# Reordering the tail of each slot (second FFN matmul, quantised transposes, maxima, residuals) and re-placing the quantised transposes in PSUM

A Trainium2 kernel in raw Bass, reviewed for correctness before it was run.

## The reference

~~~python
import numpy as np
import jax
import jax.numpy as jnp
def _softmax(x, axis=-1):
    return jax.nn.softmax(x, axis=axis)
def _gelu(x):
    return jax.nn.gelu(x, approximate=True)
def _silu(x):
    return jax.nn.silu(x)
def _sigmoid(x):
    return jax.nn.sigmoid(x)
def _layernorm(x, axis=-1, eps=1e-05):
    m = jnp.mean(x, axis=axis, keepdims=True)
    v = jnp.var(x, axis=axis, keepdims=True)
    return (x - m) / jnp.sqrt(v + eps)
def _scatter_add(tgt, idx, src, axis=0):
    return tgt.at[idx].add(src)
def _segment_sum(src, seg, n):
    return jax.ops.segment_sum(src, seg, n)
kernel_name = 'mk_xattn_ffn_d1_seqx_r2_6e580a'
def setup_inputs(seed: int=0):
    np.random.seed(seed)
    _w = jnp.asarray
    def _rec_inputs():
        import jax
        import jax.numpy as jnp
        _rk = jax.random.key(seed)
        x = -0.0002928 + 1 * jax.random.normal(jax.random.fold_in(_rk, 1), (4, 2048, 512), jnp.float32)
        _lenS = 2048 - jax.random.randint(jax.random.fold_in(_rk, 7), (4,), 0, max(1, 2048 // 4) + 1, jnp.int32)
        _lenS2 = 154 - jax.random.randint(jax.random.fold_in(_rk, 8), (4,), 0, max(1, 154 // 4) + 1, jnp.int32)
        _ctx_1024P = jax.random.normal(jax.random.fold_in(_rk, 11), (4, 16, 512), jnp.float32)
        _ctx_1024c = jax.random.dirichlet(jax.random.fold_in(_rk, 511), 0.3 * jnp.ones((16,), jnp.float32), (4, 154))
        _ctx_1024t = jnp.einsum('bsk,bkd->bsd', _ctx_1024c, _ctx_1024P)
        _ctx_1024t = _ctx_1024t * jax.lax.rsqrt(jnp.mean(jnp.square(_ctx_1024t)) + 1e-12) * 0.953939
        ctx_1024 = -1.39393e-06 + 0.999914 * (_ctx_1024t + 0.3 * jax.random.normal(jax.random.fold_in(_rk, 611), (4, 154, 512), jnp.float32))
        return (x, ctx_1024)
    x, ctx_1024 = _rec_inputs()
    def _L0_xattn_setup():
        import jax, jax.numpy as jnp
        import numpy as np
        import math
        D_MODEL = 512
        N_HEADS = 16
        key = jax.random.key(seed)
        ks = jax.random.split(key, 11)
        N, L, S = (2, 1024, 1024)
        d = D_MODEL
        s = 1.0 / math.sqrt(d)
        return {'queries': jax.random.normal(ks[0], (N, L, d), dtype=jnp.float32), 'keys': jax.random.normal(ks[1], (N, S, d), dtype=jnp.float32), 'values': jax.random.normal(ks[2], (N, S, d), dtype=jnp.float32), 'Wq': jax.random.normal(ks[3], (d, d), dtype=jnp.float32) * s, 'bq': jax.random.normal(ks[4], (d,), dtype=jnp.float32) * s, 'Wk': jax.random.normal(ks[5], (d, d), dtype=jnp.float32) * s, 'bk': jax.random.normal(ks[6], (d,), dtype=jnp.float32) * s, 'Wv': jax.random.normal(ks[7], (d, d), dtype=jnp.float32) * s, 'bv': jax.random.normal(ks[8], (d,), dtype=jnp.float32) * s, 'Wo': jax.random.normal(ks[9], (d, d), dtype=jnp.float32) * s, 'bo': jax.random.normal(ks[10], (d,), dtype=jnp.float32) * s}
    _L0_xattn_all = _L0_xattn_setup()
    _L0_xattn_in = {k: v for k, v in _L0_xattn_all.items() if k in ('Wq', 'bq', 'Wk', 'bk', 'Wv', 'bv', 'Wo', 'bo')}
    del _L0_xattn_all
    def _L0_ffn_setup():
        import jax, jax.numpy as jnp
        import numpy as np
        B, S, D_MODEL, D_HIDDEN = (4, 1024, 512, 2048)
        def act_quant(x):
            scale = 127.0 / jnp.clip(jnp.max(jnp.abs(x), axis=-1, keepdims=True), 1e-05)
            return jnp.clip(jnp.round(x * scale), -128, 127) / scale
        def weight_quant(w):
            scale = 1.0 / jnp.clip(jnp.mean(jnp.abs(w)), 1e-05)
            return jnp.clip(jnp.round(w * scale), -1, 1) / scale
        def bit_linear(x, w):
            xq = x + jax.lax.stop_gradient(act_quant(x) - x)
            wq = w + jax.lax.stop_gradient(weight_quant(w) - w)
            return jnp.einsum('bsd,hd->bsh', xq, wq)
        def depthwise_conv1d(x_bcl, w, b):
            y = jax.lax.conv_general_dilated(x_bcl, w, window_strides=(1,), padding=[(1, 1)], dimension_numbers=('NCH', 'OIH', 'NCH'), feature_group_count=x_bcl.shape[1])
            return y + b[None, :, None]
        key = jax.random.key(seed)
        ks = jax.random.split(key, 5)
        lim1 = 1.0 / np.sqrt(D_MODEL)
        lim2 = 1.0 / np.sqrt(D_HIDDEN)
        limc = 1.0 / np.sqrt(3.0)
        return {'x': jax.random.normal(ks[0], (B, S, D_MODEL), dtype=jnp.float32), 'w1': jax.random.uniform(ks[1], (D_HIDDEN, D_MODEL), jnp.float32, -lim1, lim1), 'conv_w': jax.random.uniform(ks[2], (D_HIDDEN, 1, 3), jnp.float32, -limc, limc), 'conv_b': jax.random.uniform(ks[3], (D_HIDDEN,), jnp.float32, -limc, limc), 'w2': jax.random.uniform(ks[4], (D_MODEL, D_HIDDEN), jnp.float32, -lim2, lim2)}
    _L0_ffn_all = _L0_ffn_setup()
    _L0_ffn_in = {k: v for k, v in _L0_ffn_all.items() if k in ('w1', 'conv_w', 'conv_b', 'w2')}
    del _L0_ffn_all
    return {'x': x, 'ctx_1024': ctx_1024, 'L0_xattn_Wq': _L0_xattn_in['Wq'], 'L0_xattn_bq': _L0_xattn_in['bq'], 'L0_xattn_Wk': _L0_xattn_in['Wk'], 'L0_xattn_bk': _L0_xattn_in['bk'], 'L0_xattn_Wv': _L0_xattn_in['Wv'], 'L0_xattn_bv': _L0_xattn_in['bv'], 'L0_xattn_Wo': _L0_xattn_in['Wo'], 'L0_xattn_bo': _L0_xattn_in['bo'], 'L0_ffn_w1': _L0_ffn_in['w1'], 'L0_ffn_conv_w': _L0_ffn_in['conv_w'], 'L0_ffn_conv_b': _L0_ffn_in['conv_b'], 'L0_ffn_w2': _L0_ffn_in['w2']}
def reference(x, ctx_1024, L0_xattn_Wq, L0_xattn_bq, L0_xattn_Wk, L0_xattn_bk, L0_xattn_Wv, L0_xattn_bv, L0_xattn_Wo, L0_xattn_bo, L0_ffn_w1, L0_ffn_conv_w, L0_ffn_conv_b, L0_ffn_w2):
    import jax
    import jax.numpy as jnp
    def _L0_xattn_ref(queries, keys, values, Wq, bq, Wk, bk, Wv, bv, Wo, bo):
        import jax, jax.numpy as jnp
        import numpy as np
        import math
        D_MODEL = 512
        N_HEADS = 16
        N, L, _ = queries.shape
        S = keys.shape[1]
        H = N_HEADS
        q = (queries @ Wq.T + bq).reshape(N, L, H, -1)
        k = (keys @ Wk.T + bk).reshape(N, S, H, -1)
        v = (values @ Wv.T + bv).reshape(N, S, H, -1)
        D = k.shape[-1]
        sm = jnp.einsum('nlhd,nshd->nlhs', q, k) / math.sqrt(D)
        causal_mask = jnp.triu(jnp.ones((L, S), dtype=bool), k=1)
        sm = jnp.where(causal_mask[None, :, None, :], -jnp.inf, sm)
        sm = jax.nn.softmax(sm, axis=-1)
        attn = jnp.einsum('nlhs,nshd->nlhd', sm, v)
        new_values = attn.reshape(N, L, H * D)
        return new_values @ Wo.T + bo
    def _L0_ffn_ref(x, w1, conv_w, conv_b, w2):
        import jax, jax.numpy as jnp
        import numpy as np
        B, S, D_MODEL, D_HIDDEN = (4, 1024, 512, 2048)
        def act_quant(x):
            scale = 127.0 / jnp.clip(jnp.max(jnp.abs(x), axis=-1, keepdims=True), 1e-05)
            return jnp.clip(jnp.round(x * scale), -128, 127) / scale
        def weight_quant(w):
            scale = 1.0 / jnp.clip(jnp.mean(jnp.abs(w)), 1e-05)
            return jnp.clip(jnp.round(w * scale), -1, 1) / scale
        def bit_linear(x, w):
            xq = x + jax.lax.stop_gradient(act_quant(x) - x)
            wq = w + jax.lax.stop_gradient(weight_quant(w) - w)
            return jnp.einsum('bsd,hd->bsh', xq, wq)
        def depthwise_conv1d(x_bcl, w, b):
            y = jax.lax.conv_general_dilated(x_bcl, w, window_strides=(1,), padding=[(1, 1)], dimension_numbers=('NCH', 'OIH', 'NCH'), feature_group_count=x_bcl.shape[1])
            return y + b[None, :, None]
        h = bit_linear(x, w1)
        h = depthwise_conv1d(h.transpose(0, 2, 1), conv_w, conv_b)
        h = h.transpose(0, 2, 1)
        h = jax.nn.silu(h)
        return bit_linear(h, w2)
    x = x + _L0_xattn_ref(_layernorm(x, axis=-1), ctx_1024, ctx_1024, L0_xattn_Wq, L0_xattn_bq, L0_xattn_Wk, L0_xattn_bk, L0_xattn_Wv, L0_xattn_bv, L0_xattn_Wo, L0_xattn_bo)
    x = x + _L0_ffn_ref(_layernorm(x, axis=-1), L0_ffn_w1, L0_ffn_conv_w, L0_ffn_conv_b, L0_ffn_w2)
    return x
_drawn_inputs = setup_inputs
def setup_inputs(seed=0):
    import zlib
    import numpy as np
    out = dict(_drawn_inputs(seed))
    spreads = {}
    factors = {'L0_xattn_bq': 6.479, 'L0_xattn_bk': 8.0}
    for name, (base, spread) in spreads.items():
        noise = np.random.default_rng([zlib.crc32(name.encode()), seed]).standard_normal(out[name].shape)
        drawn = base * np.exp(spread * noise) if base else spread * noise
        out[name] = jnp.asarray(drawn.astype(out[name].dtype))
    for name, factor in factors.items():
        out[name] = (out[name] * factor).astype(out[name].dtype)
    return out
~~~

## The kernel before

This version passed the check below.

Parts that the change does not touch are left out, as marked.

~~~python
from contextlib import ExitStack
import concourse.bass as bass
from concourse import mybir
ALU = mybir.AluOpType
ACT = mybir.ActivationFunctionType
AX = mybir.AxisListType
F32 = mybir.dt.float32
F16 = mybir.dt.float16
F8 = mybir.dt.float8e4
P = 128
HALF = 1536.0
ROUND = 1.5 * 2.0 ** 23
WS = 256.0
MASKED = -60000.0
EPS = 1e-5
QMAX = 127.0
def build(nc, x, ctx_in, Wq, bq, Wk, bk, Wv, bv, Wo, bo, w1, conv_w, conv_b, w2, out):
    NBATCH, L, D = x.shape
    S = ctx_in.shape[1]
    CH = w1.shape[0]
    HD = 32
    NG = D // P
    J = P // HD
    H = NG * J
    KT = D // P
    CT = CH // P
    TB = 512
    TT = TB // P
    BPB = L // TB
    NB = NBATCH * BPB
    S0, S1 = P, S - P
    SK = NBATCH * S
    SA = S0 + HD
    PAIR = 2 * S
    CG = CT // 4
    NS = NG * (J + 1)
    assert D == 512 and S0 < S <= SA and BPB == 4 and CG == 4 and TT == 4
    xf = x.rearrange("b l d -> (b l) d")
    of = out.rearrange("b l d -> (b l) d")
    kh_d = nc.dram_tensor("kh_scratch", (P, NG, SK), F16).ap()
    kl_d = nc.dram_tensor("kl_scratch", (P, NG, SK), F16).ap()
    v_d = nc.dram_tensor("v_scratch", (SK, D), F32).ap()
    def at(t, per, k):
        return t * per + k
    with ExitStack() as ctx:
        def sb(name, shape, dt):
            return ctx.enter_context(nc.sbuf_tensor(name, shape, dt))
        def sem(name):
            return ctx.enter_context(nc.semaphore(name))
# ... lines 50 to 80 left out
        pexp = sb("pexp", [P, 3, TB], F32)
        osb = sb("osb", [P, NG, TB], F32)
        xqT = sb("xqT", [P, 2, KT, TB], F16)
        srow = sb("srow", [P, 2, TB], F32)
        h = sb("h", [P, CT, TB], F32)
# ... lines 86 to 94 left out
        st1 = sb("st1", [P, TT, 6], F32)
        mv1 = sb("mv1", [P, TT, 2], F32)
        nw1 = sb("nw1", [P, 4, TT], F32)
        nb1 = sb("nb1", [P, TT], F32)
        st2 = sb("st2", [P, TT, 6], F32)
        mv2 = sb("mv2", [P, TT, 2], F32)
        nw2 = sb("nw2", [P, 4, TT], F32)
        qm1 = sb("qm1", [P, 4, TT], F32)
        qm2 = sb("qm2", [P, 4, TT], F32)
        tick = sb("tick", [P, 1], F32)
        s2 = sb("s2", [P, TT], F32)
        negm = sb("negm", [P, TT, H], F16)
        negmT = sb("negmT", [H, TB], F16)
        ps = ctx.enter_context(nc.psum_tensor("ps", [P, 8, 512], F32))
        A = [ps[:, i, :] for i in range(6)]
        F = [ps[:, 6 + i, :] for i in range(2)]
        def halves(bank, n):
            return bank.bitcast(F16)[:, 0:n]
        def hq(c):
            return h[:, c, :].bitcast(F16)[:, 0:2 * TB:2]
        def hlq(i):
            return osb[:, i, :].bitcast(F16)[:, 0:2 * D:2]
        def ah(k):
            return pexp[:].rearrange("p a t -> p (a t)").bitcast(F16)[:, k * TB:(k + 1) * TB]
        def al(k):
            return osb[:, k, :].bitcast(F16)[:, 0:2 * TB:2]
        stage = h[:].rearrange("p c t -> p (c t)")
        wnat = stage[:, 0:4 * KT * D].rearrange("p (w i k) -> p w i k", w=4, i=KT)
        w1nat = stage.rearrange("p (c k) -> p c k", k=D)
        w2nat = stage.rearrange("p (i c) -> p i c", c=CH)
        w1tern = stage.bitcast(F16)[:, 0:2 * CT * D:2].rearrange("p (c k) -> p c k", k=D)
        w2tern = stage.bitcast(F16)[:, 0:2 * CT * D:2].rearrange("p (i c) -> p i c", c=CH)
        qsv = qs[:].rearrange("p h t -> p (h t)")
        WkT = qsv[:, 0:2 * KT * D].rearrange("p (a k n) -> p a k n", a=2, k=KT)
        WvT = qsv[:, 2 * KT * D:4 * KT * D].rearrange("p (a k n) -> p a k n", a=2, k=KT)
        xrv = xr[:].rearrange("p a i d -> p (a i d)")
        ctxm = xrv[:, 0:NBATCH * D].rearrange("p (b d) -> p b d", b=NBATCH)
# ... lines 132 to 134 left out
        khl = xn[:].rearrange("p i d -> p (i d)").bitcast(F16)
        vsb = osb[:]
        V_AT = (0, 1, 2, 3, 0)
        const_ok = sem("const_ok")
# ... lines 139 to 171 left out
        sq_ok = sem("sq_ok")
        mx_ok = sem("mx_ok")
        mt_ok = sem("mt_ok")
        mtc = sem("mtc")
# ... lines 176 to 186 left out
        x2_ok = sem("x2_ok")
        ln2 = sem("ln2")
        pw2 = sem("pw2")
        xq_ok = sem("xq_ok")
        dgs_ok = sem("dgs_ok")
        xqt_ok = sem("xqt_ok")
        xqc = sem("xqc")
        sr_ok = sem("sr_ok")
        src = sem("src")
# ... lines 196 to 200 left out
        c1_ok = sem("c1_ok")
        c2_ok = sem("c2_ok")
        c2m_ok = sem("c2m_ok")
        c2p_ok = sem("c2p_ok")
        si_ok = sem("si_ok")
        pm_ok = sem("pm_ok")
        pmt_ok = sem("pmt_ok")
        fm = sem("fm")
        r2_ok = sem("r2_ok")
        r2c = sem("r2c")
        u_ok = sem("u_ok")
        v_ok = sem("v_ok")
        hq_ok = sem("hq_ok")
        y_ok = sem("y_ok")
        out_ok = sem("out_ok")
        stored = sem("stored")
        CONSTS = 17 + 3 + 2 + J + NG * (2 + J) + 1
        block = ctx.enter_context(nc.Block())
        SILUS = (range(0, 2), range(2, 4), range(4, 6), range(6, 8), range(8, 10), range(10, CT))
        LASTU = 11
        class Share:
            def __init__(self, pool, pool_last):
                self.tiles = {True: pool, False: pool_last}
            def pool(self, s):
                return self.tiles[not isinstance(s, int) or s < NB]
            def dve(self, s):
                return tuple(c for c in range(CT) if c not in self.pool(s))
            def done(self, s, c):
                of_slot = self.pool if c in self.pool(s) else self.dve
                here = of_slot(s).index(c) + 1
                if isinstance(s, int) and s >= NB:
                    return (NB - 2) * len(of_slot(0)) + (s - NB) * len(of_slot(s)) + here
                return at(s, len(of_slot(s)), here - 2 * len(of_slot(s)))
        TAP = Share((0, 1, 2, 3, 4, 5, 6, 8, 9, 10, 11, 12, 13), (0, 2, 4, 6, 8, 10, 12))
        SCALE = Share(tuple(range(0, CT, 2)), (2, 5, 8, 11, 14))
        def score_tiles(c):
            n = LASTU + 1
            return range(NS * c // n, NS * (c + 1) // n) if c < n else range(0)
        def slots(eng, slot):
            for s in range(-1, BPB - 1):
# ... lines 241 to 246 left out
        def s_is(s, n):
            return isinstance(s, int) and s == n
        def stages(s):
            if isinstance(s, int):
                return s + 1 < NB, 0 <= s < NB, 2 <= s
            return True, True, True
        @block.sync
        def _(sp):
# ... lines 255 to 259 left out
            for i, b in enumerate((bq, bo, bk, bv)):
                sp.dma_start(osb[0:1, i, :], b.rearrange("(a d) -> a d", a=1)).then_inc(brow_in, 16)
            with nc.allow_non_contiguous_dma("conv weights, once"):
                sp.dma_start(cw[:], conv_w.rearrange("(c p) o k -> p c (o k)", p=P)).then_inc(small_in, 16)
# ... lines 264 to 273 left out
            for k in range(NG):
# ... lines 275 to 278 left out
                if k == 0:
                    sp.wait_ge(su_tp, 2 * KT + 4 * KT)
                c = slice(k * CG, (k + 1) * CG)
                sp.dma_start(w1nat[:, c], w1.rearrange("(c p) k -> p c k", p=P)[:, c]).then_inc(w_nat, 16)
            sp.wait_ge(su_kvh, 2 * NG + 1)
# ... lines 284 to 305 left out
            def slot(s, m, b_static, b=None):
                do_q, do_a, do_f = stages(s)
                nxt = None
                if m == BPB - 1 and do_q:
                    nxt = b + 1 if b is not None else b_static + 1
                if do_q:
# ... lines 312 to 354 left out
        def _(pool):
# ... lines 356 to 364 left out
            gp.memset(maskt[:], 0.0).then_inc(const_ok, 1)
            gp.memset(negh[:], -HALF).then_inc(const_ok, 1)
            gp.memset(onesh[:], 1.0).then_inc(const_ok, 1)
            gp.memset(mhalf[:], -0.5).then_inc(const_ok, 1)
# ... lines 369 to 407 left out
            def slot(s, m, b_static, b=None):
# ... lines 409 to 419 left out
                if do_a:
                    for k in range(NG):
                        pool.wait_ge(ah_ok, at(s, NG, k + 1))
                        gp.tensor_tensor(al(k), osb[:, k, :], ah(k), ALU.subtract).then_inc(al_ok, 1)
                if do_f:
                    pool.wait_ge(r2c, at(s, 1, -1))
                    for c in SCALE.pool(s):
                        gp.tensor_tensor(h[:, c, :], h[:, c, :], r2[:], ALU.mult).then_inc(u_ok, 1)
                if do_a:
                    pool.wait_ge(ln2, at(s, 11, 3))
                    gp.tensor_tensor(nw2[:, 1, :], nw2[:, 0, :], mhalf[:], ALU.pow).then_inc(pw2, 1)
            slots(pool, slot)
        @block.tensor
        def _(pe):
            mm, tp = nc.tensor.matmul, nc.tensor.transpose
            pe.wait_ge(const_ok, CONSTS)
            def split_products(bank, terms, **kw):
                n = len(terms)
                for i, (a, b_) in enumerate(terms):
# ... lines 439 to 521 left out
            def slot(s, m, b_static, b=None):
# ... lines 523 to 527 left out
                def score(i):
                    gi, j = divmod(i, J + 1)
                    bank = A[i % 3]
                    if i < 3:
                        if i == 0:
                            pe.wait_ge(mx_ok, at(s, 16, 16))
                            pe.wait_ge(q_in, at(s, 192, 192))
                            pe.wait_ge(m_in, at(s, 16, 16))
# ... lines 536 to 555 left out
                def pv(i):
# ... lines 557 to 572 left out
                    r.then_inc(pv_ok, 1)
                def carry(bank):
                    mm(bank[:, 0:2], negh[:], onesh[:, 0:2], start=True, stop=True)
                def mm1_halo():
                    if ffn_before:
# ... lines 578 to 585 left out
                def mm1(c):
                    if c == 1:
                        pe.wait_ge(edge, at(s, 5, 4 - 10))
                    elif c >= 2:
                        pe.wait_ge(g_ok, at(s, 2 * CT, 2 * (c - 1) - 4 * CT))
                    elif ffn_before:
                        pe.wait_ge(out_ok, at(s, 4, 3 - 12))
                    if c or ffn_before:
                        carry(F[(c + 1) % 2])
                    for k in range(KT):
                        r = mm(F[(c + 1) % 2], w1T[:, k, c * P:(c + 1) * P], xqT[:, m % 2, k, :], start=k == 0, stop=k == KT - 1)
                    r.then_inc(h1_ok, 1)
                def turn_x(ks):
# ... lines 599 to 623 left out
                def project_out(i, k):
# ... lines 625 to 627 left out
                    if i >= 2 and k == 0:
                        pe.wait_ge(x2_ok, at(s, TT, i - 1))
                    bank = A[4 + i % 2]
                    for a, part in ((0, ah), (0, al), (1, ah)):
                        mm(bank, part(k)[:, i * P:(i + 1) * P], WoT[:, a, k, :], start=k == 0 and a == 0 and part is ah, stop=False)
                    if k == KT - 1:
                        mm(bank, onesh[0:2, 0:P], brow[:, 1, :], start=False, stop=True).then_inc(op_ok, 1)
                def query_scores(i, k):
                    mq = (m + 1) % BPB
# ... lines 637 to 642 left out
                    if n >= 2:
                        pe.wait_ge(mx_ok, at(s, 16, 16 + n - 1))
                    masked = mq == 0 and i < 2
                    for half in range(2):
                        bank = A[2 * (n % 2) + half][:, 0:PAIR]
                        r = mm(bank, qhl[:, 0, k, i * P:(i + 1) * P], kB[:, k, half * PAIR:(half + 1) * PAIR],
                               start=True, stop=not masked)
                        if masked:
                            r = mm(bank, identh[:], maskq[:, i].rearrange("p a s -> p (a s)"), start=False, stop=True)
                    r.then_inc(sq_ok, 1)
                def turn_maxima():
                    pe.wait_ge(mx_ok, at(s, 16, 32))
                    bank = halves(A[0], TB)
                    for i in range(TT):
                        r = tp(bank[0:H, i * P:(i + 1) * P], negm[:, i, :], identh[:])
                    r.then_inc(mt_ok, 1)
                def turn_xq():
                    for k in range(KT):
                        if k == 0:
                            pe.wait_ge(xq_ok, at(s, TT, TT))
                            if do_q:
                                pe.wait_ge(mx_ok, at(s, 16, 32))
                        bank = halves(A[2 + k], TB)
                        for i in range(TT):
                            r = tp(bank[:, i * P:(i + 1) * P], hlq(i)[:, k * P:(k + 1) * P], identh[:])
                        r.then_inc(xqt_ok, 1)
                    pe.wait_ge(dgs_ok, at(s, 1, 1))
                    for i in range(TT):
                        r = mm(A[1][:, i * P:(i + 1) * P], onesf[:], dgs[:, i, :], start=True, stop=True)
                    r.then_inc(sr_ok, 1)
                def turn_pm():
                    pe.wait_ge(pm_ok, at(s, 2, 2 - 4))
                    for i in range(TT):
                        for k in range(2):
                            r = tp(F[i // 2][:, (2 * (i % 2) + k) * P:(2 * (i % 2) + k + 1) * P], pm[:, k, i * P:(i + 1) * P], identf[:])
                    r.then_inc(pmt_ok, 1)
                def spread_scales():
                    pe.wait_ge(fm, at(s, 6, 6 - 12))
                    for i in range(TT):
                        r = mm(F[0][:, i * P:(i + 1) * P], onesf[:], dgr[:, i, :], start=True, stop=True)
                    r.then_inc(r2_ok, 1)
                def mm2(i, tiles=range(CT)):
                    bank = F[(i + 1) % 2]
                    if tiles[0] == 0:
                        if i == 0:
                            pe.wait_ge(hq_ok, at(s, CT, -CT))
                        if i >= 2:
                            pe.wait_ge(out_ok, at(s, 4, i - 1 - 8))
                        mm(bank, negh[0:1, :], csum2[:], start=True, stop=False)
                    for c in tiles:
                        r = mm(bank, hq(c)[:, i * P:(i + 1) * P], w2T[:, c, :], start=False, stop=c == CT - 1)
                    if tiles[-1] == CT - 1:
                        r.then_inc(y_ok, 1)
                for c in range(CT):
                    if do_f and c != LASTU + 2:
                        mm1(c)
                        if c == 0:
# ... lines 700 to 710 left out
                    if s_is(s, 1):
                        w_turn(1, c)
                        if c == CT - 1:
                            w_colsums(1)
                    if do_q and c == LASTU + 1:
                        turn_x(range(KT))
                    if do_a and c == LASTU + 1:
# ... lines 718 to 724 left out
                for k in range(NG):
                    if do_q:
                        project_q(k)
                    if do_a and k < 2:
                        spread_sums(2 * k)
                        spread_sums(2 * k + 1)
                for i in range(2):
                    if do_a:
                        for k in range(KT):
                            project_out(i, k)
                    if do_f:
                        if i == 0:
                            turn_pm()
                        else:
                            spread_scales()
                for i in range(TT):
                    for k in range(NG):
                        if do_q:
                            query_scores(i, k)
                        if do_a and i < 2:
                            project_out(i + 2, k)
                        if do_f and i >= 2:
                            mm2(0, range(2 * (NG * (i - 2) + k), 2 * (NG * (i - 2) + k) + 2))
                if do_q:
                    turn_maxima()
                if do_f:
                    mm2(1)
                    mm2(2)
                if do_a:
                    turn_xq()
                if do_f:
                    mm2(3)
            slot(-1, BPB - 1, -1)
            slot(0, 0, 0)
            slot(1, 1, 0)
            pe.wait_ge(w_step, 18)
            slot(2, 2, 0)
            with pe.Fori(0, NBATCH - 1) as b:
                for j in range(BPB):
                    slot(b * BPB + (BPB - 1 + j), (BPB - 1 + j) % BPB, None, b)
            for s in range(NB - 1, NB + 2):
                slot(s, s % BPB, s // BPB)
        @block.scalar
        def _(act):
            def copy(o, i, **kw):
                return nc.scalar.activation(o, i, ACT.Copy, **kw)
            n = 0
            for k in range(KT):
                for half in range(2):
                    act.wait_ge(su_tp, n + 1)
                    copy(ctxT[:, 0, k, half * PAIR:(half + 1) * PAIR], A[n % 2][:, 0:PAIR]).then_inc(su_hi, 1)
                    n += 1
            for WT in (WkT, WvT, WqT, WoT):
                for k in range(KT):
                    act.wait_ge(su_tp, n + 1)
                    copy(WT[:, 0, k, :], A[n % 2][:, :], scale=WS).then_inc(su_hi, 1)
                    n += 1
            n = 0
            for k in range(NG):
                for half in range(2):
# ... lines 785 to 787 left out
                    o = (k % 2) * 2 * SK + half * PAIR
                    copy(khl[:, o:o + PAIR], A[2 + n % 2][:, 0:PAIR], scale=HD ** -0.5 / WS).then_inc(su_kvh, 1)
                    n += 1
            for b_ in range(-1, NBATCH):
# ... lines 792 to 796 left out
                for rows in (slice(bb * HD, bb * HD + S1) for bb in range(NBATCH)) if b_ < 0 else (slice(0, P),):
                    r = copy(vsb[rows, V_AT[b_ + 1], :], A[2 + n % 2][rows, :], scale=1.0 / WS)
                r.then_inc(su_kvh, 1)
                n += 1
            act.wait_ge(small_in, 32)
            def slot(s, m, b_static, b=None):
                do_q, do_a, do_f = stages(s)
                def exp(i):
                    act.wait_ge(s_ok, at(s, NS, i + 1))
# ... lines 806 to 808 left out
                def o_copy(k):
                    act.wait_ge(pv_ok, at(s, NS, (J + 1) * (k + 1)))
                    if k == 0 and not (isinstance(s, int) and s == 0):
                        act.wait_ge(xqt_ok, at(s, KT, 0))
                    if k == 0 and isinstance(s, int) and s == 0:
                        for q in v_out:
                            act.wait_ge(q, 64)
                    copy(osb[:, k, :], A[3 + 2 * (k % 2)]).then_inc(o_ok, 1)
                def tap0(c):
                    act.wait_ge(g_ok, at(s, 2 * CT, 2 * (c + 1) - 4 * CT))
                    if c == 0:
                        if isinstance(s, int) and s == 2:
                            act.wait_ge(w_tp, 2 * CT)
                        else:
                            act.wait_ge(y_ok, at(s, TT, -2 * TT))
                    nc.scalar.activation(h[:, c, :], g[:, c % 4, 0:TB], ACT.Identity, bias=cb[:, c:c + 1],
                                         scale=cw[:, c, 0:1]).then_inc(c0_ok, 1)
                def silu(c):
                    act.wait_ge(c2p_ok if c in TAP.pool(s) else c2_ok, TAP.done(s, c))
                    nc.scalar.activation(h[:, c, :], h[:, c, :], ACT.Silu).then_inc(si_ok, 1)
                def r2_copy():
                    act.wait_ge(r2_ok, at(s, 1, -1))
                    copy(r2[:], F[0]).then_inc(r2c, 1)
                def rounded(c):
                    act.wait_ge(u_ok if c in SCALE.pool(s) else v_ok, SCALE.done(s, c))
                    copy(hq(c), h[:, c, :], bias=HALF).then_inc(hq_ok, 1)
                def normalise1():
                    act.wait_ge(ln1, at(s, 7, 14))
# ... lines 837 to 841 left out
                    for i in range(TT):
                        nc.scalar.activation(xn[:, i, :], xr[:, (m + 1) % 4, i, :], ACT.Identity, bias=nb1[:, i:i + 1],
                                             scale=nw1[:, 2, i:i + 1]).then_inc(xn_ok, 1)
                def x_high(k):
                    act.wait_ge(xt_ok, at(s, KT, KT + k + 1))
                    if k == 0 and do_a:
                        act.wait_ge(q_ok, at(s, NG, NG))
                    copy(hl[:, 0, k, :], A[k]).then_inc(xth, 1)
                def q_high(k):
                    act.wait_ge(q_ok, at(s, NG, NG + k + 1))
                    if k == 0 and do_a:
                        act.wait_ge(q_in, at(s, 192, 192))
                    copy(qhl[:, 0, k, :], A[k], scale=1.0 / WS).then_inc(qh_ok, 1)
                def at_high(k):
                    act.wait_ge(at_ok, at(s, NG, k + 1))
                    copy(ah(k), osb[:, k, :]).then_inc(ah_ok, 1)
                for c in range(CT + 1):
                    if do_a:
                        for i in score_tiles(c):
                            exp(i)
                            if i % (J + 1) == 3 and i > J:
                                o_copy(i // (J + 1) - 1)
                    if do_f and c >= 1:
                        tap0(c - 1)
                    if do_q and c == 9:
                        normalise1()
                    if do_q and c == LASTU + 1:
                        for k in range(KT):
                            x_high(k)
                    if do_a and c == LASTU + 1:
                        o_copy(NG - 1)
                    if do_f and do_a and c > LASTU:
                        for k in SILUS[c - LASTU - 1]:
                            silu(k)
                    if do_f and not do_a and c >= 4:
                        silu(c - 4)
                if do_a:
                    at_high(0)
                    at_high(1)
                if do_f:
                    for k in SILUS[CT - LASTU] if do_a else range(CT - 3, CT):
                        silu(k)
                if do_a:
                    at_high(2)
                    at_high(3)
                if do_q:
                    for k in range(NG):
                        q_high(k)
                if do_f:
                    r2_copy()
                    for c in range(CT):
                        rounded(c)
                if do_q:
                    act.wait_ge(mt_ok, at(s, 1, 2))
                    if do_a:
                        act.wait_ge(m_in, at(s, 16, 16))
                    copy(negmT[:], halves(A[0], TB)[0:H, :]).then_inc(mtc, 1)
                if do_a:
                    act.wait_ge(ln2, at(s, 11, 11))
                    for i in range(TT):
                        nc.scalar.activation(hlq(i), osb[:, i, :], ACT.Copy, bias=HALF, scale=qm1[:, 3, i:i + 1]).then_inc(xq_ok, 1)
                    for k in range(KT):
                        act.wait_ge(xqt_ok, at(s, KT, k + 1))
                        copy(xqT[:, m % 2, k, :], halves(A[2 + k], TB)).then_inc(xqc, 1)
                    act.wait_ge(sr_ok, at(s, 1, 1))
                    copy(srow[:, m % 2, :], A[1]).then_inc(src, 1)
            slots(act, slot)
        @block.vector
        def _(dve):
            ve = nc.vector
            dve.wait_ge(const_ok, CONSTS)
            dve.wait_ge(brow_in, 64)
            bl = pm[0:1, :, :].rearrange("p a t -> p (a t)").bitcast(F16).rearrange("p (a t) -> p a t", a=4)
            ve.tensor_scalar(osb[0:1, :, :], osb[0:1, :, :], WS, None, ALU.mult).then_inc(bias_ok, 1)
            dve.wait_ge(bias_ok, 1)
            for a, row in ((0, brow), (2, kvrow)):
                r = ve.tensor_copy(row[0:1, :, :], osb[0:1, a:a + 2, :])
            r.then_inc(bias_ok, 1)
            dve.wait_ge(bias_ok, 2)
            for a, row in ((0, brow), (2, kvrow)):
                r = ve.tensor_tensor(bl[:, a:a + 2], osb[0:1, a:a + 2, :], row[0:1, :, :], ALU.subtract)
            r.then_inc(bias_ok, 1)
            n = 0
# ... lines 925 to 966 left out
            def w_copy(w, c):
                dve.wait_ge(w_tp, w * CT + c + 1)
                src_ = halves(F[c % 2], 512)
                if w == 0:
                    o = w1T[:, :, c * P:(c + 1) * P]
# ... lines 972 to 990 left out
            def slot(s, m, b_static, b=None):
                do_q, do_a, do_f = stages(s)
                mf = m % 2
                mt = (m + 2) % BPB
# ... lines 995 to 1015 left out
                def edges():
# ... lines 1017 to 1021 left out
                    else:
                        dve.wait_ge(src, at(s, 1, 0))
                        ve.tensor_copy(se[:, 1:2], srow[:, r_, 0:1]).then_inc(edge, 1)
                        ve.tensor_copy(xe[:, :, 1:2], xqT[:, r_, :, 0:1]).then_inc(edge, 1)
                def halo():
                    dve.wait_ge(halo_ok, at(s, 1, -1))
# ... lines 1028 to 1035 left out
                    else:
                        ve.tensor_copy(xe[:, :, 0:1], xqT[:, mf, :, TB - 1:TB])
                        ve.tensor_copy(se[:, 0:1], srow[:, mf, TB - 1:TB]).then_inc(edge, 1)
                def dequant(c):
# ... lines 1040 to 1061 left out
                def scales2():
# ... lines 1063 to 1075 left out
                    r.then_inc(fm, 1)
                def x_low(k):
                    dve.wait_ge(xth, at(s, KT, KT + k + 1))
                    ve.tensor_tensor(hl[:, 1, k, :], A[k], hl[:, 0, k, :], ALU.subtract).then_inc(xtl, 1)
# ... lines 1080 to 1088 left out
                def attention(k):
                    dve.wait_ge(rb_ok, at(s, NG, k + 1))
                    ve.tensor_tensor(osb[:, k, :], osb[:, k, :], A[5 - k % 2], ALU.mult).then_inc(at_ok, 1)
                def residual(i):
                    dve.wait_ge(op_ok, at(s, TT, i + 1))
                    ve.scalar_tensor_tensor(out=xr[:, m, i, :], in0=A[4 + i % 2], scalar=1.0 / WS, in1=xr[:, m, i, :],
# ... lines 1095 to 1097 left out
                    if i == TT - 1:
                        r.then_inc(ln2, 1)
                def maximum(i, k):
                    n = i * NG + k
# ... lines 1102 to 1105 left out
                    ve.tensor_reduce(negm[:, i, k * J:(k + 1) * J].rearrange("p (b e) -> p b e", b=2), banks,
                                     AX.X, ALU.max, negate=True).then_inc(mx_ok, 1)
                def scaled(c):
                    dve.wait_ge(r2c, at(s, 1, -1))
                    ve.tensor_tensor(h[:, c, :], h[:, c, :], r2[:], ALU.mult).then_inc(v_ok, 1)
                def norm2():
                    dve.wait_ge(ln2, at(s, 11, 1))
                    ve.memset(tick[:], 0.0)
                    for i in range(TT):
                        r = ve.bn_aggr(mv2[:, i, :], st2[:, i, :])
                    r.then_inc(ln2, 1)
                    dve.wait_ge(ln2, at(s, 11, 2))
                    ve.tensor_scalar(nw2[:, 0, :], mv2[:, :, 1], EPS, None, ALU.add).then_inc(ln2, 1)
                def quantise():
                    dve.wait_ge(pw2, at(s, 1, 1))
                    rsqrt(ln2, s, 11, 3, nw2)
                    dve.wait_ge(op_ok, at(s, TT, TT))
                    for i in range(TT):
                        r = ve.tensor_scalar(osb[:, i, :], xr[:, m, i, :], mv2[:, i, 0:1], nw2[:, 2, i:i + 1],
                                             ALU.subtract, ALU.mult)
                    r.then_inc(ln2, 1)
                    dve.wait_ge(ln2, at(s, 11, 7))
                    ve.tensor_reduce(qm1[:, 0, :], osb[:], AX.X, ALU.max, apply_absolute_value=True).then_inc(ln2, 1)
                    dve.wait_ge(ln2, at(s, 11, 8))
                    ve.tensor_scalar(qm1[:, 1, :], qm1[:, 0, :], EPS, None, ALU.max).then_inc(ln2, 1)
                    dve.wait_ge(ln2, at(s, 11, 9))
                    ve.reciprocal(qm1[:, 2, :], qm1[:, 1, :])
                    ve.tensor_scalar(qm1[:, 0, :], qm1[:, 1, :], mw[:, 0, 3:4], None, ALU.mult).then_inc(ln2, 1)
                    dve.wait_ge(ln2, at(s, 11, 10))
                    ve.tensor_scalar(qm1[:, 3, :], qm1[:, 2, :], QMAX, None, ALU.mult).then_inc(ln2, 1)
                    dve.wait_ge(ln2, at(s, 11, 11))
                    if not (isinstance(s, int) and s == 0):
                        dve.wait_ge(sr_ok, at(s, 1, 0))
                    for i in range(TT):
                        r = ve.tensor_scalar(dgs[:, i, :], identf[:], qm1[:, 0, i:i + 1], None, ALU.mult)
                    r.then_inc(dgs_ok, 1)
                def result(i):
                    dve.wait_ge(y_ok, at(s, TT, i + 1 - 2 * TT))
                    ve.scalar_tensor_tensor(out=xr[:, (m + 2) % 4, i, :], in0=F[(i + 1) % 2], scalar=s2[:, i:i + 1],
                                            in1=xr[:, (m + 2) % 4, i, :], op0=ALU.mult, op1=ALU.add).then_inc(out_ok, 1)
                if do_f:
                    edges()
                for c in range(CT + 2):
# ... lines 1149 to 1156 left out
                        w_mean(1)
                    if s_is(s, 0) and c == 9:
                        w_quant(1)
                    if s_is(s, 1) and 2 <= c:
                        w_copy(1, c - 2)
                        if c == CT + 1:
                            w_bias(1)
                    if do_f:
                        if c < CT:
                            dequant(c)
                        if c >= 2:
                            taps(c - 2)
                    if do_q and 2 <= c < 2 + TT:
                        norm1_part(c - 2)
                    if do_q and c == 6:
                        norm1_stats()
                    if do_q and c == 8:
                        norm1()
                    if do_q and c in (13, 14):
                        x_low(2 * (c - 13))
                        x_low(2 * (c - 13) + 1)
                    if do_a and c == 15:
                        reciprocal()
                for part in range(2):
                    if do_a:
                        attention(2 * part)
                        attention(2 * part + 1)
                    if do_f:
                        absmax(part)
                if do_q:
                    q_low(0)
                    q_low(1)
                if do_f:
                    scales2()
                if do_q:
                    q_low(2)
                    q_low(3)
                if do_a:
                    residual(0)
                if do_f and not do_a:
                    for c in SCALE.dve(s):
                        scaled(c)
                for i in range(TT):
                    for k in range(NG):
                        if do_q:
                            maximum(i, k)
                        if do_f and do_a and i < 2:
                            scaled(SCALE.dve(s)[NG * i + k])
                    if do_a and i < TT - 1:
                        residual(i + 1)
                        if i == TT - 2:
                            norm2()
                if do_f:
                    result(0)
                if do_a:
                    quantise()
                if do_f:
                    for i in range(1, TT):
                        result(i)
            slot(-1, BPB - 1, -1)
            slot(0, 0, 0)
            slot(1, 1, 0)
            slot(2, 2, 0)
            with dve.Fori(0, NBATCH - 1) as b:
                for j in range(BPB):
                    slot(b * BPB + (BPB - 1 + j), (BPB - 1 + j) % BPB, None, b)
            for s in range(NB - 1, NB + 2):
                slot(s, s % BPB, s // BPB)
_INS = ["x", "ctx_1024", "L0_xattn_Wq", "L0_xattn_bq", "L0_xattn_Wk", "L0_xattn_bk", "L0_xattn_Wv", "L0_xattn_bv",
        "L0_xattn_Wo", "L0_xattn_bo", "L0_ffn_w1", "L0_ffn_conv_w", "L0_ffn_conv_b", "L0_ffn_w2"]
def kernel(**inputs):
    import numpy as np
    import concourse.bacc as bacc
    from concourse.bass_utils import run_bass_kernel_spmd
    nc = bacc.Bacc("TRN2", target_bir_lowering=False, num_devices=1)
    arrays, args = {}, []
    for name in _INS:
        a = np.ascontiguousarray(inputs[name])
        arrays[f"in_{name}"] = a
        args.append(nc.dram_tensor(f"in_{name}", a.shape, mybir.dt.from_np(a.dtype), kind="ExternalInput").ap())
    out = nc.dram_tensor("out", inputs["x"].shape, F32, kind="ExternalOutput").ap()
    build(nc, *args, out)
    r = run_bass_kernel_spmd(nc, [arrays], core_ids=[0])
    return r.results[0]["out"]
~~~

## The change

The change shortens the serial tail of each pipeline slot. The quantised activations are transposed into banks 4 and 5, two half-bank results per bank. They then no longer wait for the query maxima to release banks 2 and 3, and they run before `turn_maxima`. The second FFN matmul is spread over the last two rounds of query scores, and `quantise` with the first two results moves ahead of the last round of maxima. Silu, residual and low-part work on ScalarE and VectorE is shifted to match.

~~~diff
--- before.py
+++ after.py
@@ -109,8 +109,10 @@
         A = [ps[:, i, :] for i in range(6)]
         F = [ps[:, 6 + i, :] for i in range(2)]
         def halves(bank, n):
             return bank.bitcast(F16)[:, 0:n]
+        def xq_half(k):
+            return A[4 + k // 2].bitcast(F16)[:, (k % 2) * TB:(k % 2 + 1) * TB]
         def hq(c):
             return h[:, c, :].bitcast(F16)[:, 0:2 * TB:2]
         def hlq(i):
             return osb[:, i, :].bitcast(F16)[:, 0:2 * D:2]
@@ -215,9 +217,9 @@
         out_ok = sem("out_ok")
         stored = sem("stored")
         CONSTS = 17 + 3 + 2 + J + NG * (2 + J) + 1
         block = ctx.enter_context(nc.Block())
-        SILUS = (range(0, 2), range(2, 4), range(4, 6), range(6, 8), range(8, 10), range(10, CT))
+        SILUS = (range(0, 0), range(0, 2), range(2, 5), range(5, 8), range(8, 11), range(11, CT))
         LASTU = 11
         class Share:
             def __init__(self, pool, pool_last):
                 self.tiles = {True: pool, False: pool_last}
@@ -659,14 +661,15 @@
                 def turn_xq():
                     for k in range(KT):
                         if k == 0:
                             pe.wait_ge(xq_ok, at(s, TT, TT))
-                            if do_q:
-                                pe.wait_ge(mx_ok, at(s, 16, 32))
-                        bank = halves(A[2 + k], TB)
+                        bank = xq_half(k)
                         for i in range(TT):
                             r = tp(bank[:, i * P:(i + 1) * P], hlq(i)[:, k * P:(k + 1) * P], identh[:])
                         r.then_inc(xqt_ok, 1)
+                def spread_row():
+                    if do_q:
+                        pe.wait_ge(mx_ok, at(s, 16, 32))
                     pe.wait_ge(dgs_ok, at(s, 1, 1))
                     for i in range(TT):
                         r = mm(A[1][:, i * P:(i + 1) * P], onesf[:], dgs[:, i, :], start=True, stop=True)
                     r.then_inc(sr_ok, 1)
@@ -743,16 +746,17 @@
                             query_scores(i, k)
                         if do_a and i < 2:
                             project_out(i + 2, k)
                         if do_f and i >= 2:
-                            mm2(0, range(2 * (NG * (i - 2) + k), 2 * (NG * (i - 2) + k) + 2))
+                            mm2(2 * (i - 2), range(CG * k, CG * (k + 1)))
+                    if do_f and i == 2:
+                        mm2(1)
+                if do_a:
+                    turn_xq()
                 if do_q:
                     turn_maxima()
-                if do_f:
-                    mm2(1)
-                    mm2(2)
                 if do_a:
-                    turn_xq()
+                    spread_row()
                 if do_f:
                     mm2(3)
             slot(-1, BPB - 1, -1)
             slot(0, 0, 0)
@@ -874,36 +878,34 @@
                         for k in SILUS[c - LASTU - 1]:
                             silu(k)
                     if do_f and not do_a and c >= 4:
                         silu(c - 4)
-                if do_a:
-                    at_high(0)
-                    at_high(1)
                 if do_f:
                     for k in SILUS[CT - LASTU] if do_a else range(CT - 3, CT):
                         silu(k)
                 if do_a:
-                    at_high(2)
-                    at_high(3)
+                    for k in range(NG):
+                        at_high(k)
                 if do_q:
                     for k in range(NG):
                         q_high(k)
                 if do_f:
                     r2_copy()
                     for c in range(CT):
                         rounded(c)
+                if do_a:
+                    act.wait_ge(ln2, at(s, 11, 11))
+                    for i in range(TT):
+                        nc.scalar.activation(hlq(i), osb[:, i, :], ACT.Copy, bias=HALF, scale=qm1[:, 3, i:i + 1]).then_inc(xq_ok, 1)
+                    for k in range(KT):
+                        act.wait_ge(xqt_ok, at(s, KT, k + 1))
+                        copy(xqT[:, m % 2, k, :], xq_half(k)).then_inc(xqc, 1)
                 if do_q:
                     act.wait_ge(mt_ok, at(s, 1, 2))
                     if do_a:
                         act.wait_ge(m_in, at(s, 16, 16))
                     copy(negmT[:], halves(A[0], TB)[0:H, :]).then_inc(mtc, 1)
                 if do_a:
-                    act.wait_ge(ln2, at(s, 11, 11))
-                    for i in range(TT):
-                        nc.scalar.activation(hlq(i), osb[:, i, :], ACT.Copy, bias=HALF, scale=qm1[:, 3, i:i + 1]).then_inc(xq_ok, 1)
-                    for k in range(KT):
-                        act.wait_ge(xqt_ok, at(s, KT, k + 1))
-                        copy(xqT[:, m % 2, k, :], halves(A[2 + k], TB)).then_inc(xqc, 1)
                     act.wait_ge(sr_ok, at(s, 1, 1))
                     copy(srow[:, m % 2, :], A[1]).then_inc(src, 1)
             slots(act, slot)
         @block.vector
@@ -1123,8 +1125,10 @@
                     for i in range(TT):
                         r = ve.tensor_scalar(osb[:, i, :], xr[:, m, i, :], mv2[:, i, 0:1], nw2[:, 2, i:i + 1],
                                              ALU.subtract, ALU.mult)
                     r.then_inc(ln2, 1)
+                    if do_f:
+                        result(0)
                     dve.wait_ge(ln2, at(s, 11, 7))
                     ve.tensor_reduce(qm1[:, 0, :], osb[:], AX.X, ALU.max, apply_absolute_value=True).then_inc(ln2, 1)
                     dve.wait_ge(ln2, at(s, 11, 8))
                     ve.tensor_scalar(qm1[:, 1, :], qm1[:, 0, :], EPS, None, ALU.max).then_inc(ln2, 1)
@@ -1171,11 +1175,11 @@
                     if do_q and c == 6:
                         norm1_stats()
                     if do_q and c == 8:
                         norm1()
-                    if do_q and c in (13, 14):
-                        x_low(2 * (c - 13))
-                        x_low(2 * (c - 13) + 1)
+                    if do_q and c == 13:
+                        for k in range(KT):
+                            x_low(k)
                     if do_a and c == 15:
                         reciprocal()
                 for part in range(2):
                     if do_a:
@@ -1192,28 +1196,32 @@
                     q_low(2)
                     q_low(3)
                 if do_a:
                     residual(0)
+                    residual(1)
                 if do_f and not do_a:
                     for c in SCALE.dve(s):
                         scaled(c)
                 for i in range(TT):
+                    if i == 3:
+                        if do_a:
+                            quantise()
+                        elif do_f:
+                            result(0)
+                        if do_f:
+                            result(1)
                     for k in range(NG):
                         if do_q:
                             maximum(i, k)
                         if do_f and do_a and i < 2:
                             scaled(SCALE.dve(s)[NG * i + k])
-                    if do_a and i < TT - 1:
-                        residual(i + 1)
-                        if i == TT - 2:
+                    if do_a and i < 2:
+                        residual(i + 2)
+                        if i == 1:
                             norm2()
                 if do_f:
-                    result(0)
-                if do_a:
-                    quantise()
-                if do_f:
-                    for i in range(1, TT):
-                        result(i)
+                    result(2)
+                    result(3)
             slot(-1, BPB - 1, -1)
             slot(0, 0, 0)
             slot(1, 1, 0)
             slot(2, 2, 0)
~~~

## The check

The check is the build for the chip, then a run in the instruction-level simulator with its race detector on. The run must end, and the outputs must be finite and agree with the reference within bounds. The ways it can end:

A. it passes
B. a data race: two accesses to the same memory (SBUF, PSUM or DRAM) that nothing orders, a PSUM bank conflict among them
C. a semaphore race: a wait that different increments can meet, or an increment or clear that is not ordered with a wait and can change what the wait sees
D. deadlock or hang: instructions wait on each other for ever, whether the build finds the cycle, the simulator stops, or the run times out
E. NaN or inf turns up in an output or on the way
F. wrong values: finite, but they differ from the reference by more than the check allows
G. a read of memory that was never written or still holds another tile's data, or an access out of bounds
H. the build refuses the kernel: no space, an operand or instruction that the hardware rules do not allow, or a check of the builder such as low-precision accumulation
I. the chip stops the program with an error

## The review, before the run

**PSUM banks 4 and 5 in `turn_xq` (least trusted).** The old code used `halves(A[2 + k], TB)`, one bank per `k`. The new `xq_half(k)` is `A[4 + k // 2].bitcast(F16)[:, (k % 2) * TB:(k % 2 + 1) * TB]`. So k=0 takes bytes 0–1023 of bank 4 and k=1 takes bytes 1024–2047 of the same bank. k=2 and k=3 share bank 5 in the same way.

- The writer is PE: four transposes per `k`, then `r.then_inc(xqt_ok, 1)`. Its only wait is at k == 0, on `xq_ok`.
- The reader is ScalarE: `act.wait_ge(xqt_ok, at(s, KT, k + 1))`, then `copy(xqT[:, m % 2, k, :], xq_half(k))`.
- Once `xqt_ok` shows k=0 done, ScalarE reads bank 4 while PE goes straight on to the k=1 transposes into bank 4, on all 128 partitions. PE has no wait on `xqc` between the two, so nothing orders the read against those writes.
- The pair k=2 and k=3 repeats this on bank 5.
- The bytes are disjoint, but the Trainium skill's PSUM page says a TensorE write and a ScalarE read collide on the same bank × quadrant even at disjoint columns.
- By the skill's rates a 512-element PSUM read on ScalarE takes more than half a microsecond, and four 128-column transposes a few hundred nanoseconds. The two really overlap.
- The first slot with `do_a` (s = 0) already reaches this.

**Earlier and later users of banks 4 and 5.** The last earlier reader is `residual(3)`. `turn_xq` waits `xq_ok`, ScalarE waits `ln2` at 11, and that follows `residual(3)` on VectorE. The copies still precede the `srow` copy on ScalarE. Under the old mapping bank 4 was free at `xqc` 3 and bank 5 at 4. The new need is 2 and 4, so waits written for the old mapping still suffice. The wait lines themselves are left out.

**Banks 0 and 1.** `turn_maxima` and `spread_row` both wait `mx_ok` at 32. Dropping that wait from `turn_xq` is safe because it no longer touches banks 2 and 3.

**FFN banks.** `mm2(0)` and `mm2(2)` use F[1]; `mm2(1)` and `mm2(3)` use F[0].
- `mm2(2)` waits for `result(0)`, and `mm2(3)` waits for `result(1)`.
- The chunks `range(CG * k, CG * (k + 1))` cover 16 tiles. The start fires at k=0 and `y_ok` at k=3.
- There are four `y_ok` and four `out_ok` per slot, still in order 0..3.

**Deadlock.**
- `result(0)` inside `quantise` needs `mm2(0)`. The interleaved `query_scores(2, 3)` has n=11 and needs maxima 0..9; VectorE has issued 0..11 by then.
- `mm2(0)` needs 16 `hq_ok`. All eight VectorE `scaled` tiles come in rounds 0 and 1, so this holds.
- `result(1)` needs `mm2(1)`, which comes before `query_scores(3, 0)`.
- `query_scores(3, 2)` needs `maximum(3, 0)`. That follows `quantise` and `result(1)`, and neither needs round 3.
- ScalarE now takes xq, then `mt_ok`, then `sr_ok`. PE produces them in that order.
- `residual(1)` needs `project_out(1)`, which PE runs before the query scores. No cycle.
- `x_low(2)` and `x_low(3)` at c == 13 need `x_high` from ScalarE's c == 12, which is already ahead.

**Silu and high parts.** The new `SILUS` ranges cover 0..15 once. The last one taken inside the loop is silu(10) at c == 16, after `tap0(15)`. Moving all of `at_high` after the silus only delays it.

**Edge slots.** With `do_a` false, `elif do_f: result(0)` keeps four results. With `do_f` false, `quantise` skips the result. `ln2` still counts 11 per slot.

**Shapes and numerics.** The half-bank slice is 512 of 1024 fp16 elements, contiguous and word-aligned. Transposes do not accumulate, so clearing the bank's bits for k=1 leaves the k=0 data alone. The arithmetic is unchanged.

The remaining doubt is whether the detector judges PSUM by bank or only by bytes. By bytes alone, no other fault shows.

Chances: A 0.17, B 0.72, C 0.02, D 0.04, E 0.01, F 0.02, G 0.01, H 0.005, I 0.005.

Forecast: B

## The result

The version failed with a data race.

~~~text
PsumBankConflict: PSUM bank conflict (core 0): Activation READ(ps) and the earlier PE WRITE(ps) both use PSUM bank 4, partitions 0-31, and nothing orders them: the earlier instruction is PE instruction #810 and engine Activation is only synchronized with PE instructions through #806. Two engines may not access one 2048-byte PSUM bank within the same 32-partition quadrant at the same time, reads included and whether or not their bytes overlap (here partitions 0-127 on PE and 0-127 on Activation): the bank is one single-ported RAM per partition and the hardware does not arbitrate. On trn2 the NEFF runs to completion and NRT reports TRAINIUM_NC_ERROR_TYPE_PSUM_COLLISION (NRT_EXEC_COMPLETED_WITH_ERR, code 1004), a colliding read can return corrupted data and a colliding Activation or DVE write is mostly dropped; measured for every pairing of a PE write, an Activation read or write and a DVE read or write in one block, clean across quadrants and across banks. Order the two with a semaphore wait, or put them on different banks. (neuron-cc's scheduler fences such pairs, in a pass concourse does not run; Tile serializes the accesses to each PSUM bank.)
Prior Instruction I-2425 :  PE Matmult out=[dt.float16@ps_set+4992:[[8192, 128], [1, 128]]] in=[dt.float16@identh_set:[[128, 128], [1, 128]], dt.float16@osb_set+3328:[[4096, 128], [2, 128]]] start_tensor_calc=True stop_tensor_calc=True is_transpose=True tile_size=(128, 128) tile_position=(0, 0)  update:S[xqt_ok]++1
Current Instruction I-7561 : ACT Activation wait:S[xqt_ok]>=1 out=[dt.float16@xqT_set:[[4096, 128], [1, 512]]] in=[dt.float16@ps_set+4096:[[8192, 128], [1, 512]], 0, 1, 0] func=ActivationFunctionType.Copy  update:S[xqc]++1
~~~

## The repair

A later version passed the same check. Against the failing version:

~~~diff
--- before.py
+++ after.py
@@ -891,19 +891,19 @@
                 if do_f:
                     r2_copy()
                     for c in range(CT):
                         rounded(c)
                 if do_a:
                     act.wait_ge(ln2, at(s, 11, 11))
                     for i in range(TT):
                         nc.scalar.activation(hlq(i), osb[:, i, :], ACT.Copy, bias=HALF, scale=qm1[:, 3, i:i + 1]).then_inc(xq_ok, 1)
                     for k in range(KT):
-                        act.wait_ge(xqt_ok, at(s, KT, k + 1))
+                        act.wait_ge(xqt_ok, at(s, KT, k + 2 - k % 2))
                         copy(xqT[:, m % 2, k, :], xq_half(k)).then_inc(xqc, 1)
                 if do_q:
                     act.wait_ge(mt_ok, at(s, 1, 2))
                     if do_a:
                         act.wait_ge(m_in, at(s, 16, 16))
                     copy(negmT[:], halves(A[0], TB)[0:H, :]).then_inc(mtc, 1)
                 if do_a:
                     act.wait_ge(sr_ok, at(s, 1, 1))
                     copy(srow[:, m % 2, :], A[1]).then_inc(src, 1)
~~~

## Why

**Placement.** The change replaces `bank = halves(A[2 + k], TB)` with `bank = xq_half(k)`. The old form gave each of the four transposed tiles its own bank, 2 to 5. The new form, `A[4 + k // 2].bitcast(F16)[:, (k % 2) * TB:(k % 2 + 1) * TB]`, puts k=0 and k=1 in bank 4 and k=2 and k=3 in bank 5.

**Signalling.** The hand-over stayed at one tile. PE issues four transposes per `k` and ends with `r.then_inc(xqt_ok, 1)`. Its only wait in `turn_xq` is at `k == 0`. ScalarE still uses `act.wait_ge(xqt_ok, at(s, KT, k + 1))`. That wait releases the k=0 copy as soon as k=0 is transposed, while PE moves on to k=1 in the same bank. No wait on `xqc` stands between the two groups on PE.

**Matching the message.** Offsets are in fp16 elements.
- Bank 4 begins at 8192 bytes, which is element 4096. The reader at `ps_set+4096` over 512 elements is therefore the k=0 half.
- The k=1 half begins at 4608, and its fourth transpose at 4608 + 3·128 = 4992. That is the writer's address.
- The writer's input also fits: `hlq(3)` begins at 3·1024 = 3072, and k=1 adds 128·2 = 256, giving 3328.
- The wait `S[xqt_ok]>=1` is `at(s, 4, 1)` with s = 0, the first slot with `do_a`.
- The gap from #806 to #810 is four instructions. This fits the k=0 transpose that raises `xqt_ok` being #806, and the four k=1 transposes being #807 to #810.

The byte ranges are disjoint, as the message allows: the rule is per bank and quadrant. The k=2 and k=3 pair has the same form on bank 5. The run stopped at the first report, so that pair is read from the code.

**Repair.** The one changed line is `act.wait_ge(xqt_ok, at(s, KT, k + 2 - k % 2))`. For k = 0, 1, 2, 3 the offsets become 2, 2, 4, 4. ScalarE starts on a bank only after both halves are written, and PE's next transposes go to bank 5.

It cures the fault, because the PE writes now precede the reads through a real semaphore. The count is reachable: PE raises `xqt_ok` four times per slot with no wait on ScalarE's copies in between. The bank 4 copies may still overlap the bank 5 transposes. What is lost is starting the first copy of each bank one tile earlier.

**What is not involved.** The repair leaves the new `SILUS`, the `mm2` order, `spread_row`, the earlier `quantise`, and the moved `residual` and `x_low` calls as they were. The version with them passes, so none of them causes a failure of this check. The lines that keep the next slot's writers off banks 4 and 5 are partly left out above. The passing run is the evidence that they suffice.

## On a chip

It would probably harm a chip run: the Trainium skill's PSUM page reports that a TensorE write and a ScalarE read on one bank and quadrant raise `PSUM_COLLISION`, even at disjoint columns, with status 1004, and that colliding readers mostly get wrong data. Here PE writes k=1 straight after the signal that releases ScalarE's k=0 read, so overlap is likely. This kernel was not run on a chip.

## The review in hindsight

The review was right in letter, place and slot. The deciding step was to put the new bank map beside the unchanged signalling: "Once `xqt_ok` shows k=0 done, ScalarE reads bank 4 while PE goes straight on to the k=1 transposes into bank 4", followed by "PE has no wait on `xqc` between the two". It did not let the disjoint bytes settle the matter, because it judged PSUM by bank and quadrant.

It also named s = 0 as the first slot to reach the fault, which the tool's wait value of 1 confirms. Its remaining doubt, whether the detector judges by bank or by bytes, is answered by the message: "whether or not their bytes overlap".

Its clearances of deadlock, edge slots, silu order and the FFN banks are consistent with the repaired version, which keeps those parts and passes. No real flaw shows.

## What to carry to other kernels

When a change packs several results into one PSUM bank, recheck the granularity of every semaphore that hands those results over. A wait that covers one tile does not order the reader against another engine's writes of a second tile in the same bank and quadrants; check that the reader waits for those writes too, or that their writer waits for the reader. Disjoint columns give no protection between two engines, so list the users of PSUM by bank and quadrant.
